# A change to a kernel

A Trainium2 kernel in raw Bass. Each change is traced through the code before it is run; then its result is given, and at the end why.

## The inputs

From the reference program:

~~~python
kernel_name = 'mk_adaln_d2_jaxref_r4_48ee40'
~~~

The reference program's inputs, by name, type and shape:

~~~text
L0_attn_x: float32 [4, 1024, 256]
L0_attn_w_qkv: float32 [768, 256]
L0_attn_w_conv1: float32 [256]
L0_ffn_Wr: float32 [48, 256]
L0_ffn_W1: float32 [48, 4, 256, 256]
L0_ffn_b1: float32 [48, 4, 256]
L0_ffn_W2: float32 [48, 4, 256, 64]
L0_ffn_b2: float32 [48, 4, 64]
L0_c: float32 [4, 256]
L0_wmod: float32 [256, 1536]
L1_attn_Wq: float32 [256, 16, 64]
L1_attn_Wk: float32 [256, 16, 64]
L1_attn_Wv: float32 [256, 16, 64]
L1_attn_Wo: float32 [16, 64, 256]
L1_attn_proj: float32 [64, 64]
L1_attn_W1: float32 [256, 1024]
L1_attn_b1: float32 [1024]
L1_attn_W2: float32 [1024, 256]
L1_attn_b2: float32 [256]
L1_attn_ln1_g: float32 [256]
L1_attn_ln1_b: float32 [256]
L1_attn_ln2_g: float32 [256]
L1_attn_ln2_b: float32 [256]
L1_ffn_W1: float32 [256, 1024]
L1_ffn_b1: float32 [1024]
L1_ffn_quantum_phases: float32 [1024]
L1_ffn_quantum_weights_real: float32 [1024]
L1_ffn_quantum_weights_imag: float32 [1024]
L1_ffn_W2: float32 [1024, 256]
L1_ffn_b2: float32 [256]
L1_c: float32 [4, 256]
L1_wmod: float32 [256, 1536]
~~~

## The kernel

This version passes the check below. Parts that the changes do not touch are left out, as marked.

~~~python
from contextlib import ExitStack
import concourse.bass as bass
from concourse import mybir
ALU = mybir.AluOpType
ACT = mybir.ActivationFunctionType
AX = mybir.AxisListType
F32 = mybir.dt.float32
F32R = mybir.dt.float32r
I32 = mybir.dt.int32
U32 = mybir.dt.uint32
P = 128
B, N, D = 4, 1024, 256
T = B * N
NT = T // P
TB = N // P
KD = D // P
G = 4
GT = G * P
NG = NT // G
E, S, M = 48, 4, 256
KS = D // S
CAP = int(1.5 * T / E)
H, DH, MF = 16, 64, 64
HD = H * DH
CH = HD // P
DFF = 1024
CF = DFF // P
# ... lines 28 to 32 left out
SA, CA, GA, SB, CB, GB = range(6)
# ... lines 34 to 36 left out
class Steps:
    def __init__(self, eng, sem, base=0):
        self.eng, self.sem, self.base, self.n = eng, sem, base, 0
    def start(self, base):
        self.base, self.n = base, 0
    def mark(self, ins):
        self.n += 1
        ins.then_inc(self.sem, 1)
    def sync(self):
        self.eng.wait_ge(self.sem, self.base + self.n)
    def __call__(self, ins):
        self.mark(ins)
# ... lines 49 to 54 left out
    def sb(self, name, shape, dt=F32):
        return self.ctx.enter_context(self.nc.sbuf_tensor(name, shape, dt))
    def ps(self, name, shape, dt=F32):
        return self.ctx.enter_context(self.nc.psum_tensor(name, shape, dt))
    def sem(self, name):
        handle = self.nc.alloc_semaphore(name=name)
        self.signals.append(handle)
        return handle
# ... lines 63 to 66 left out
def layer_norm_stats(v, mv_spare, st, mv, var, tiles, x_tile, eps, var_ready):
    for j in range(tiles):
        v.mark(v.eng.bn_stats(st[:, j, :], x_tile(j)))
    v.sync()
    v.eng.memset(mv_spare[:], 0.0)
    for j in range(tiles):
        v.mark(v.eng.bn_aggr(mv[:, j, :], st[:, j, :]))
    v.sync()
    v.eng.tensor_scalar(var[:, 0:tiles], mv[:, 0:tiles, 1], eps, None, ALU.add).then_inc(var_ready, 1)
# ... lines 76 to 82 stand in the diff
        c_rows = t.sb("c_rows", [B, 2, D])
        c_exp, cT = t.sb("c_exp", [P, 2, KD, B]), t.sb("cT", [P, 2, KD, B])
        wmod, rows = t.sb("wmod", [P, 2, KD, 6 * D]), t.sb("rows", [B, 2, 6, D])
# ... lines 86 to 92 stand in the diff
        st, mv, var, rstd = t.sb("st0", [P, TB, 6]), t.sb("mv0", [P, NT, 2]), t.sb("var0", [P, NT]), t.sb("rstd0", [P, NT])
        pT, probe, sums = t.sb("pT", [P, KD]), t.sb("probe", [P, KD, 2 * B]), t.sb("probe_sums", [P, 2 * B])
        dot, moved, coef, pair = t.sb("dot", [P, NT]), t.sb("moved", [P, NT]), t.sb("coef", [P, NT]), t.sb("pair", [P, 2, NT])
# ... lines 96 to 98 left out
        tok_inv = t.sb("tok_inv", [P, NT])
        ring, wide, mix_ps = t.ps("front_ring", [P, 3, 512]), t.ps("front_wide", [P, B, D]), t.ps("front_mix", [P, 512])
        tiny, tiny2 = t.ps("front_tiny", [P, 512]), t.ps("front_tiny2", [P, 512])
        mod = g.modb[:].rearrange("p b (s d) -> p b s d", s=6)
        gain, shift = g.modT[:, GAIN_A], g.modT[:, SHIFT_A]
        by_batch = lambda ap: ap.rearrange("p (b j) -> p b j", b=B)
# ... lines 105 to 118 stand in the diff
        w_turned, w_copied, probe_done, probed, sum_done = (mk.sem("f_w_turned"), mk.sem("w_copied"), mk.sem("probe_done"), mk.sem("probed"),
                                                            mk.sem("probe_sum_done"))
        x_turned, xT_ready, dots_done, var_ready, rstd_ready = (mk.sem("x_turned"), mk.sem("f_xT_ready"), mk.sem("dots_done"), mk.sem("f_var"),
# ... lines 122 to 126 left out
        value_probe_done, value_probed, sum2_done, dots2_done = (mk.sem("value_probe_done"), mk.sem("value_probed"), mk.sem("value_sum_done"),
                                                                 mk.sem("dots2_done"))
# ... lines 129 to 134 left out
        rows_done, rows_copied, rows_ready, rows_out, gate_in = mk.sem("rows_done"), mk.sem("rows_copied"), mk.sem("rows_ready"), mk.sem("rows_out"), mk.sem("f_gate_in")
        own = mk.sem("front_dve")
        with nc.Block() as block:
            @block.sync
            def _(sp):
# ... lines 140 to 150 stand in the diff
                for s in (GA, GB):
                    sp.dma_start(mod[:, :, s, :], g.mod_dram[0].rearrange("b (s d) -> b s d", s=6)[:, s, :].partition_broadcast(P)).then_inc(gate_in, 16)
                sp.wait_ge(zeroed, 4)
                for part in g.expert_sums:
                    for i in range(4):
                        sp.dma_start(part.rearrange("(i p r) d -> i p (r d)", i=4, p=P)[i], zero[:]).then_inc(zero_out, 16)
# ... lines 157 to 161 left out
            def _(act):
# ... lines 163 to 166 left out
                act.wait_ge(c_turned, 1)
                act.activation(c_exp[:].rearrange("p l k b -> p (l k b)"), C_T, ACT.Exp, scale=-1.0).then_inc(c_exped, 1)
# ... lines 169 to 187 stand in the diff
                act.activation(mix[:], mix_ps[0:B, 0:D], ACT.Copy).then_inc(mix_copied, 1)
                act.wait_ge(small_in, 32)
            @block.gpsimd
            def _(pool):
# ... lines 192 to 204 left out
                for b in range(B):
                    tiles = slice(b * TB, (b + 1) * TB)
                    pool.wait_ge(var_ready, b + 1)
                    rsqrt_rows(pool, rstd[:, tiles], var[:, tiles], g.minus_half, TB, rstd_ready)
                for l in range(2):
                    gate, gains, size_l, sign_l = rows[:, l, GA::3, :], rows[:, l, CA::3, :], size[:, l], sign[:, l]
                    step = lambda n: pool.wait_ge(gates_step, 5 * l + n)
                    pool.wait_ge(rows_copied, l + 1)
# ... lines 213 to 225 left out
            def _(dve):
                v = Steps(dve, own)
                def statistics(b):
# ... lines 229 to 241 stand in the diff
                            else:
# ... lines 243 to 271 stand in the diff
                v.mark(dve.tensor_tensor(probe[:, :, 0:B], gain, every, ALU.mult))
# ... lines 273 to 288 stand in the diff
                dve.sem_inc(coef_ready, 1)
                v(dve.tensor_tensor(pair[:, 0, :], coef[:], mv[:, :, 0], ALU.mult))
                dve.sem_inc(pair_ready, 1)
                row_sums()
                v(dve.tensor_tensor(g.tok[:], pair[:, 1, :], pair[:, 1, :], ALU.subtract))
                dve.sem_inc(tok_ready, 1)
                dve.wait_ge(all_done, 1)
                v(dve.tensor_reduce(totals[:], ALL.rearrange("p (s j) -> p s j", j=TB), AX.X, ALU.add))
                v(dve.scalar_tensor_tensor(offset[:], shift, float(D) ** -0.5, per_half(totals[:, B:2 * B]), ALU.mult, ALU.mult))
                dve.wait_ge(mix_turned, 1)
                v(dve.tensor_tensor(mixT[:], halves(MIX), per_half(totals[:, 0:B]), ALU.subtract))
                v(dve.tensor_tensor(mixT[:], mixT[:], gain, ALU.mult))
# ... lines 301 to 303 left out
                v(dve.reduce_max(small[:, 0:1], wide[0:B, 0, :], AX.X))
# ... lines 305 to 311 left out
                v(dve.tensor_copy(attnT[:], halves(ATTN)))
                dve.sem_inc(attnT_ready, 1)
                dve.wait_ge(value_probe_done, 1)
                v.mark(dve.tensor_tensor(probe[:, :, 0:B], gain, halves(VALUE), ALU.mult))
# ... lines 316 to 328 stand in the diff
                dve.wait_ge(peak_turned, 1)
                v(dve.reduce_max(peak_row[:], PEAK_T, AX.X))
# ... lines 331 to 333 left out
                v(dve.tensor_tensor(by_batch(dot[:]), by_batch(dot[:]), per_tile(PEAKS), ALU.add))
# ... lines 335 to 343 left out
                v(dve.reciprocal(tok_inv[:], g.tok[:]))
                v(dve.tensor_tensor(g.tok[:], g.tok[:], tok_inv[:], ALU.mult))
                dve.wait_ge(all2_done, 1)
                v(dve.tensor_reduce(totals[:], ALL2.rearrange("p (s j) -> p s j", j=TB), AX.X, ALU.add))
                v.mark(dve.reciprocal(inv[:], totals[:, B:2 * B]))
                v.mark(dve.tensor_tensor(offset[:], shift, per_half(totals[:, B:2 * B]), ALU.mult))
                dve.wait_ge(mix_turned, 2)
                v(dve.tensor_tensor(mixT[:], halves(MIX2), per_half(totals[:, 0:B]), ALU.subtract))
                v(dve.tensor_tensor(mixT[:], mixT[:], gain, ALU.mult))
                v(dve.tensor_tensor(mixT[:], mixT[:], offset[:], ALU.add))
                v(dve.tensor_tensor(mixT[:], mixT[:], per_half(inv[:]), ALU.mult))
                for k in range(KD):
# ... lines 356 to 364 stand in the diff
                    pe.wait_ge(x_in[n // 2], 16)
                    for k in range(KD):
                        u = KD * n + k
                        if u >= 2:
                            pe.wait_ge(xT_ready, u - 1)
# ... lines 370 to 377 stand in the diff
                    return last
                def sum_of(out, parts):
                    for i, part in enumerate(parts):
# ... lines 381 to 390 stand in the diff
                    pe.wait_ge(mix_copied, n)
# ... lines 392 to 403 stand in the diff
                                         start=(k == 0), stop=(k == KD - 1))
                    if n == 2:
                        last.then_inc(rows_done, 1)
                pe.wait_ge(ident_done, 2)
                pe.wait_ge(c_in, 32)
                for l in range(2):
                    for k in range(KD):
                        i = (l * KD + k) * B
                        last = pe.transpose(C_T[:, i:i + B], c_rows[:, l, k * P:(k + 1) * P], g.ident[0:B, 0:B])
                last.then_inc(c_turned, 1)
                pe.wait_ge(w_in, 32)
                for i in range(2):
                    for k in range(KD):
                        for j in range(KD):
                            last = pe.transpose(wide[:, 2 * i + k, j * P:(j + 1) * P], wqkv[:, 2 + 2 * i + j, k * P:(k + 1) * P], g.ident[:])
                last.then_inc(w_turned, 1)
                for i in range(KD):
                    for k in range(KD):
                        last = pe.matmul(PROBE[:, i:i + 1], wqkv[:, k, i * P:(i + 1) * P], wconv[:, k:k + 1], start=(k == 0), stop=(k == KD - 1))
# ... lines 423 to 466 stand in the diff
                        last = pe.matmul(VALUE[:, i * B:(i + 1) * B], wqkv[:, 4 + k, i * P:(i + 1) * P], attnT[:, k, :],
                                         start=(k == 0), stop=(k == KD - 1))
# ... lines 469 to 491 stand in the diff
TOP = 8
def expert_choice(nc, mk, g, a):
    HALF = T // 2
    LOW = 64
    ROWS = LOW + E
    with ExitStack() as ctx:
# ... lines 498 to 503 left out
        weight = t.sb("weight", [P, E])
# ... lines 505 to 507 left out
        mod = g.modb[:].rearrange("p b (s d) -> p b s d", s=6)
# ... lines 509 to 512 left out
        with ExitStack() as c2:
            r = Maker(nc, c2)
            logits = r.sb("logits", [ROWS, HALF])
            with ExitStack() as c3:
                t = Maker(nc, c3)
                z, hg = t.sb("z", [P, 2, G, D]), t.sb("hg", [P, 2, G, D])
                hT = t.sb("hT", [P, 2, KD, GT])
                wrT = t.sb("wrT", [P, KD, E])
                st, mv, var, rstd, shift = (t.sb("st1", [P, G, 6]), t.sb("mv1", [P, 2, G, 2]), t.sb("var1", [P, 2, G]), t.sb("rstd1", [P, 2, G]),
                                            t.sb("shift1", [P, 2, G]))
                tp, lp, back = t.ps("tp1", [P, 2, KD, GT]), t.ps("lp1", [P, 2, GT]), t.ps("back1", [P, G, D])
# ... lines 524 to 527 left out
                logits_done, logits_out, wrT_done, wrT_copied = (mk.sem("ec_logits"), mk.sem("ec_logits_out"), mk.sem("ec_wrT"),
                                                                 mk.sem("ec_wrT_copied"))
                h_out = [mk.sem("ec_h_out0"), mk.sem("ec_h_out1")]
                part = lambda n: slice(LOW * (n // (NG // 2)), LOW * (n // (NG // 2)) + E)
                with nc.Block() as block:
# ... lines 533 to 549 left out
                    def _(dve):
                        v = Steps(dve, own)
                        def update(n):
                            for j in range(n * G, (n + 1) * G):
                                row = g.x[:, j, :]
                                v.mark(dve.scalar_tensor_tensor(row, g.gated[:, n // 2, :], g.tok[:, j:j + 1], row, ALU.mult, ALU.add))
                            v.sync()
                        def statistics(n):
                            if n >= 2:
                                dve.wait_ge(z_ready, n - 1)
                            layer_norm_stats(v, g.spare, st, mv[:, n % 2], var[:, n % 2], G, lambda j: g.x[:, n * G + j, :], LN_EPS, var_ready)
# ... lines 561 to 563 left out
                        def logits_copy(n):
                            dve.wait_ge(logits_done, n + 1)
# ... lines 566 to 581 stand in the diff
                        def normalise(n):
                            act.wait_ge(shift_ready, n + 1)
                            if n >= 2:
                                act.wait_ge(turned, n - 1)
                            for j in range(G):
                                last = act.activation(z[:, n % 2, j, :], g.x[:, n * G + j, :], ACT.Identity, scale=rstd[:, n % 2, j:j + 1],
                                                      bias=shift[:, n % 2, j:j + 1])
                            last.then_inc(z_ready, 1)
                        def modulate(n):
                            act.wait_ge(turned, n + 1)
                            if n >= 2:
                                act.wait_ge(logits_done, n - 1)
                            for k in range(KD):
                                last = act.activation(hT[:, n % 2, k, :], tp[:, n % 2, k, :], ACT.Identity,
                                                      scale=g.modT[:, GAIN_B, k, n // 2:n // 2 + 1], bias=g.modT[:, SHIFT_B, k, n // 2:n // 2 + 1])
# ... lines 597 to 602 left out
                        act.wait_ge(wrT_done, 1)
                        act.activation(wrT[:], lp[:, 0, 0:KD * E].rearrange("p (k e) -> p k e", k=KD), ACT.Copy).then_inc(wrT_copied, 1)
# ... lines 605 to 614 stand in the diff
                        rows(NG - 1)
                    @block.tensor
                    def _(pe):
                        for k in range(KD):
                            pe.transpose(lp[:, 0, k * E:(k + 1) * E], g.wr[:, k * P:(k + 1) * P], g.ident[0:E, 0:E])
                            for i in range(2):
                                last = pe.transpose(tp[:, 1, 0, (2 * k + i) * 2 * E:(2 * k + i + 1) * 2 * E],
# ... lines 622 to 627 stand in the diff
                                pe.wait_ge(hT_ready, n - 1)
                            for c in range(KD):
# ... lines 630 to 635 stand in the diff
                            for j in range(G):
                                for c in range(KD):
                                    last = pe.transpose(back[:, j, c * P:(c + 1) * P], hT[:, n % 2, c, j * P:(j + 1) * P], g.ident[:])
# ... lines 639 to 647 stand in the diff
                at = t.sb("at", [ROWS, CAP], U32)
                at_f = t.sb("at_f", [ROWS, CAP])
# ... lines 650 to 666 left out
                with nc.Block() as block:
                    @block.sync
                    def _(sp):
                        for e in range(RING):
                            load_expert(sp, e, e)
                        sp.dma_start(mod[:, :, 0:GB, :], g.mod_dram[1].rearrange("b (s d) -> b s d", s=6)[:, 0:GB, :].partition_broadcast(P)).then_inc(mod_in, 16)
                        sp.dma_start(g.b1_elu[:], columns(a["L1_attn_b1"]), allow_slow_non_contiguous=True).then_inc(cols_in, 16)
                        for i, name in enumerate(("ln1_g", "ln1_b")):
                            sp.dma_start(g.ln1_col[:, i, :], columns(a[f"L1_attn_{name}"]), allow_slow_non_contiguous=True).then_inc(cols_in, 16)
                        mod_columns = g.mod_dram[1].rearrange("b (s k p) -> s k p b", s=6, k=KD)
                        for k in range(KD):
                            sp.dma_start(g.gain_col[:, k, :], mod_columns[CB, k], allow_slow_non_contiguous=True).then_inc(cols_in, 16)
                            sp.dma_start(g.shift_col[:, k, :], mod_columns[SB, k], allow_slow_non_contiguous=True).then_inc(cols_in, 16)
                        for i, name in enumerate(("b1", "quantum_phases", "quantum_weights_real", "quantum_weights_imag")):
# ... lines 681 to 725 left out
                    def _(act):
# ... lines 727 to 730 left out
                        for i in range(2):
                            at = slice(i * DH, (i + 1) * DH)
# ... lines 733 to 802 left out
        with ExitStack() as c2:
# ... lines 804 to 807 left out
            xT = t.sb("xT", [P, 2, KD, P])
# ... lines 809 to 827 left out
            with nc.Block() as block:
# ... lines 829 to 836 left out
                def _(pool):
# ... lines 838 to 871 left out
                    for done in added:
                        pool.wait_ge(done, 16 * (E // 2))
                @block.scalar
                def _(act):
                    def x_copy(e, q):
                        act.wait_ge(turned, e + 2)
                        act.activation(xT[:, q % 2], x_ps[:, q % 2, 0:D].rearrange("p (k n) -> p k n", k=KD), ACT.Copy).then_inc(xT_ready, 1)
# ... lines 879 to 881 left out
                    def weigh(e, q):
                        act.wait_ge(y_biased, e + 1)
                        act.wait_ge(y_free, e + 1)
                        act.activation(y[:, q % 2, :], biased_y[:, q % 2, :], ACT.Copy, scale=weight[:, bass.ds(e, 1)]).then_inc(y_ready, 1)
# ... lines 886 to 972 left out
def performer_keys(nc, mk, g, a, f):
    use, order = key_ring_order()
    with ExitStack() as ctx:
        t = Maker(nc, ctx)
        mod = g.modb[:].rearrange("p b (s d) -> p b s d", s=6)
        hk = t.sb("hk", [P, KV_RING, G, D])
        hT, w, dash = f.hT, f.w, f.wide
# ... lines 980 to 984 left out
        acc, ring = t.ps("k_acc", [P, KD, HD]), t.ps("k_ring", [P, 2, HD])
# ... lines 986 to 1001 left out
        with nc.Block() as block:
# ... lines 1003 to 1059 left out
            def _(dve):
# ... lines 1061 to 1071 left out
                def statistics(n):
                    tile = lambda j: g.x[:, n * G + j, :]
                    layer_norm_stats(v, g.spare, st, mv, var, G, tile, LN_EPS, var_ready)
                def rows(n):
# ... lines 1076 to 1082 left out
                    dve.tensor_tensor(h, h, mod[:, b:b + 1, SA, :].to_broadcast([P, G, D]), ALU.add).then_inc(h_ready, 1)
                def turned_low(n):
                    dve.wait_ge(turn_high, n + 1)
                    part = [x[:, n % 2] for x in hT]
# ... lines 1087 to 1179 left out
            def _(act):
# ... lines 1181 to 1216 left out
                act.wait_ge(dash_done, NT)
# ... lines 1218 to 1221 left out
            def _(pe):
# ... lines 1223 to 1238 left out
                def project(kind, i, done):
# ... lines 1240 to 1243 left out
                    project_tile(pe, slot(u), [x[:, n % 2] for x in hT], w[0 if kind == "key" else 1], i % G).then_inc(done, 1)
# ... lines 1245 to 1299 left out
def performer_queries(nc, mk, g, a, f):
    use, order = query_ring_order()
    with ExitStack() as ctx:
        t = Maker(nc, ctx)
        mod = g.modb[:].rearrange("p b (s d) -> p b s d", s=6)
        HQ = 3
        hq = t.sb("hq", [P, HQ, G, D])
        hT, w = f.hT, f.w
# ... lines 1308 to 1314 left out
        ring, turn_ps, out_ps = t.ps("q_ring", [P, 2, HD]), t.ps("q_turn_ps", [P, CH, P]), t.ps("q_out_ps", [P, 2, 512])
# ... lines 1316 to 1327 left out
        own, gate_in = mk.sem("q_dve"), mk.sem("gate_in")
        freed = {"turn": turn_low, "query": squared, "dash": shifted, "kv": kv_ready, "out": kv_out_ready}
        by_head = lambda ap: ap.rearrange("p (h m) -> p h m", h=H)
        with nc.Block() as block:
            @block.sync
            def _(sp):
# ... lines 1334 to 1339 left out
                for b in range(B):
                    sp.dma_start(mod[:, b, SA, :], a["L1_attn_ln2_b"].partition_broadcast(P)).then_inc(ln2_b_in, 16)
                for n in (1, 0, 2):
                    load(n)
                sp.dma_start(mod[:, :, GB, :], g.mod_dram[1].rearrange("b (s d) -> b s d", s=6)[:, GB, :].partition_broadcast(P)).then_inc(gate_in, 16)
                sp.wait_ge(gate_in, 16)
# ... lines 1346 to 1353 left out
            def _(pool):
                pool.wait_ge(ln2_b_in, 16 * B)
                pool.tensor_tensor(mod[:, :, SA, :], mod[:, :, GA, :], mod[:, :, SA, :], ALU.mult).then_inc(x_shift, 1)
# ... lines 1357 to 1361 left out
            def _(dve):
                v = Steps(dve, own)
                def turned_low(n):
                    part = [x[:, n % 2] for x in hT]
# ... lines 1366 to 1368 left out
                def scale_sums(b):
                    for k in range(KD):
                        part = f.sums[:, b, k, :]
                        dve.tensor_scalar(part, part, alpha[:, b:b + 1], eps_sum[:, b, k:k + 1], ALU.mult, ALU.add).then_inc(scaled, 1)
# ... lines 1373 to 1385 left out
                def normalise(i):
                    row = e[:, i % 3, :]
                    dve.wait_ge(exp_done, i + 1)
                    v.sync()
                    v(dve.scalar_tensor_tensor(prod.rearrange("p (i d) -> p i d", i=B), row.rearrange("p (i d) -> p i d", i=B), KERN_EPS,
                                               f.ksum(i // TB), ALU.add, ALU.mult))
                    v(dve.tensor_reduce(total[:], by_head(prod), AX.X, ALU.add))
                    v(dve.reciprocal(inv[:], total[:]))
                    dve.scalar_tensor_tensor(by_head(row), by_head(row), KERN_EPS, inv[:].unsqueeze(2).to_broadcast([P, H, MF]),
                                             ALU.add, ALU.mult).then_inc(normed, 1)
                def finish(i):
# ... lines 1397 to 1399 left out
                    row = hq[:, i // G % HQ, i % G, :]
                    dve.tensor_tensor(row, out_ps[:, i % 2, 0:D], row, ALU.add).then_inc(finished, 1)
# ... lines 1402 to 1425 left out
            def _(act):
                def turned_high(n):
                    act.wait_ge(turned, n)
                    act.activation(hT[0][:, n % 2], slot(use["turn", n]).rearrange("p (k n) -> p k n", k=KD), ACT.Copy).then_inc(turn_high, 1)
# ... lines 1430 to 1471 left out
            def _(pe):
# ... lines 1473 to 1485 left out
                def project(kind, i, done):
# ... lines 1487 to 1490 left out
                    project_tile(pe, slot(u), [x[:, n % 2] for x in hT], w[0 if kind == "query" else 1], i % G).then_inc(done, 1)
# ... lines 1492 to 1498 left out
                def outputs(i):
                    pe.wait_ge(crossed_out, i + 1)
                    pe.wait_ge(kv_out_ready, 2 * (i // TB) + 2)
# ... lines 1502 to 1545 left out
def performer(nc, mk, g, a):
    with ExitStack() as ctx:
# ... lines 1548 to 1554 left out
        f.hT = (t.sb("hT_hi", [P, 2, KD, GT], F32R), t.sb("hT_lo", [P, 2, KD, GT], F32R))
        f.wide = t.sb("wide_rows", [P, 2, G, HD])
        f.peak, f.h_sum = t.sb("key_peak", [P, B]), t.sb("key_h_sum", [P, NG, KD])
        two = t.sb("key_totals", [P, 2, B, D])
        mod = g.modb[:].rearrange("p b (s d) -> p b s d", s=6)
# ... lines 1560 to 1563 left out
RINGS = 6
HALVES = 2 * G
PAIRS = G // 2
# ... lines 1567 to 1576 left out
def networks(nc, mk, g, a, y_dram, out):
# ... lines 1578 to 1585 left out
    with ExitStack() as ctx:
        t = Maker(nc, ctx)
        mod = g.modb[:].rearrange("p b (s d) -> p b s d", s=6)
        gain, b2_gate, gate = mod[:, :, CA, :], mod[:, :, SA, :], mod[:, :, GB, :]
# ... lines 1590 to 1596 left out
        first = t.sb("ff_first", [P, 2, GT])
# ... lines 1598 to 1605 left out
        part = t.sb("ff_part", [P, 2, CF])
        b1, offset, angle = t.sb("ff_b1", [P, CF, B]), t.sb("ff_offset", [P, CF, B]), t.sb("ff_angle", [P, CF, B])
        b2 = t.sb("ff_b2", [P, 1, D])
        ring, down = t.ps("ff_ring", [P, RINGS, GT]), t.ps("ff_down", [P, PAIRS, 2, D])
# ... lines 1610 to 1626 left out
        with nc.Block() as block:
# ... lines 1628 to 1652 left out
            def _(act):
# ... lines 1654 to 1656 left out
                def normalise(n):
                    act.wait_ge(shift_ready, n + 1)
                    if n >= 2:
                        act.wait_ge(full, turn_use(n - 2, KD - 1) + 1)
                    for j in range(G):
                        source = rows[:, n % 2, j, :] if is_elu(n) else g.x[:, (n - NG) * G + j, :]
                        last = act.activation(rows[:, n % 2, j, :], source, ACT.Identity, scale=rstd[:, j:j + 1], bias=shift[:, j:j + 1])
                    last.then_inc(rows_ready, 1)
# ... lines 1665 to 1693 left out
                for n in range(ITEMS):
                    if n == NG:
                        act.wait_ge(angles, 1)
                        act.activation(wav[:, SINE, :], part[:, 0, :], ACT.Sin, scale=FULL)
                        act.activation(wav[:, COSINE, :], part[:, 1, :], ACT.Sin, scale=FULL).then_inc(sines, 1)
# ... lines 1699 to 1973 left out
        mk = Maker(nc, ctx)
# ... lines 1975 to 1989 left out
            g.modT, g.gated, g.tok = w.sb("modT", [P, 4, KD, B]), w.sb("gated", [P, B, D]), w.sb("tok", [P, NT])
# ... lines 1991 to 2015 left out
~~~

## The check

Each version is built for the chip and then run in the instruction-level simulator with its race detector on. The run must end, and the outputs must be finite and agree with the reference within bounds. A version can fail by a data race, a semaphore race, a deadlock, NaN or inf, wrong values, a read of memory that it has not written, or a refusal by the build. The simulator fills memory that was never written with NaN and refuses most reads of bytes that still belong to an earlier tile.

## Change 1, to the kernel above

~~~diff
--- before.py
+++ after.py
@@ -76,7 +76,7 @@
 def rsqrt_rows(pool, rstd, var, minus_half, tiles, rstd_ready):
     pool.tensor_tensor(rstd[:, 0:tiles], var[:, 0:tiles], minus_half[:, 0:tiles], ALU.pow).then_inc(rstd_ready, 1)
 SHIFT_A, GAIN_A, SHIFT_B, GAIN_B = range(4)
-PE_TILES = 2 * TB
+FIRST_TILES, SECOND_TILES, FRONT_UPDATES = 2 * TB, 3 * TB // 2, 2 * G
 def front(nc, mk, g, a):
     with ExitStack() as ctx:
         t = Maker(nc, ctx)
@@ -86,7 +86,7 @@
         size, sign = t.sb("size", [B, 2, 2, D]), t.sb("sign", [B, 2, 2, D])
         wqkv, wconv = t.sb("f_wqkv", [P, 6, D]), t.sb("f_wconv", [P, KD])
         wT = t.sb("wkvT", [P, 2, KD, D])
-        xT = t.sb("front_xT", [P, KD, PE_TILES * P])
+        xT = t.sb("front_xT", [P, KD, FIRST_TILES * P])
         eye, masked, mix = t.sb("eye_b", [P, B, B]), t.sb("masked", [P, NT, B]), t.sb("mix", [B, D])
         spread, junk, sums_x = t.sb("probe_spread", [P, KD, B, P]), t.sb("junk", [P, D]), t.sb("sums_x", [P, B, D])
         zero = t.sb("f_zero", [P, 2048])
@@ -105,14 +105,15 @@
         per_tile = lambda ap: ap.unsqueeze(2).to_broadcast([P, B, TB])
         per_half = lambda ap: ap.unsqueeze(1).to_broadcast([P, KD, B])
         halves = lambda ap: ap.rearrange("p (k b) -> p k b", k=KD)
-        C_T, MOD_T, SUM, ALL, ATTN, SUM2, PEAK_T, PEAKS, ALL2 = (tiny[:, 0:16], tiny[:, 16:48], tiny[:, 48:56], tiny[:, 64:128], tiny[:, 128:136],
+        C_T, MODT_A, SUM, ALL, ATTN, SUM2, PEAK_T, PEAKS, ALL2 = (tiny[:, 0:16], tiny[:, 16:32], tiny[:, 48:56], tiny[:, 64:128], tiny[:, 128:136],
                                                                  tiny[:, 136:144], tiny[0:B, 144:272], tiny[:, 272:276], tiny[:, 288:352])
-        PROBE, DOT, MIX, VALUE, DOT2, MIX2 = (tiny2[:, 0:2], tiny2[:, 32:32 + PE_TILES], tiny2[:, 64:72], tiny2[:, 72:80], tiny2[:, 96:96 + PE_TILES],
+        PROBE, DOT, MIX, VALUE, DOT2, MIX2 = (tiny2[:, 0:2], tiny2[:, 32:32 + FIRST_TILES], tiny2[:, 64:72], tiny2[:, 72:80], tiny2[:, 96:96 + SECOND_TILES],
                                               tiny2[:, 128:136])
         c_in, w_in, small_in, wmod_in = mk.sem("c_in"), mk.sem("w_in"), mk.sem("small_in"), [mk.sem("wmod_in0"), mk.sem("wmod_in1")]
         x_in = [mk.sem(f"x_in{b}") for b in range(B)]
         spread1_ready, wide_probe_done, mix_copied, mix_turned = (mk.sem("spread1_ready"), mk.sem("wide_probe_done"), mk.sem("mix_copied"),
                                                                   mk.sem("mix_turned"))
+        modT_b_done, modT_b_copied, first_done = mk.sem("modT_b_done"), mk.sem("modT_b_copied"), mk.sem("first_values_done")
         gates_step, sums_x_ready = mk.sem("gates_step"), mk.sem("sums_x_ready")
         zeroed, ident_done, zero_out = mk.sem("zeroed"), mk.sem("ident_done"), mk.sem("zero_out")
         c_turned, c_exped, c_ready, modT_done = mk.sem("c_turned"), mk.sem("c_exped"), mk.sem("c_ready"), mk.sem("modT_done")
@@ -140,11 +141,12 @@
                 sp.dma_start(c_rows[:, 0, :], a["L0_c"]).then_inc(c_in, 16)
                 sp.dma_start(c_rows[:, 1, :], a["L1_c"]).then_inc(c_in, 16)
                 source = a["L0_attn_x"].rearrange("b (t p) d -> b p t d", p=P)
+                weight = [a[f"L{l}_wmod"].rearrange("(k p) n -> p k n", p=P) for l in range(2)]
+                sp.dma_start(wmod[:, 0, :, 0:2 * D], weight[0][:, :, 0:2 * D]).then_inc(wmod_in[0], 16)
                 for b in range(B):
-                    if b == 2:
-                        sp.dma_start(wmod[:, 0], a["L0_wmod"].rearrange("(k p) n -> p k n", p=P)).then_inc(wmod_in[0], 16)
                     sp.dma_start(g.x[:, b * TB:(b + 1) * TB, :], source[b]).then_inc(x_in[b], 16)
-                sp.dma_start(wmod[:, 1], a["L1_wmod"].rearrange("(k p) n -> p k n", p=P)).then_inc(wmod_in[1], 16)
+                sp.dma_start(wmod[:, 0, :, 2 * D:], weight[0][:, :, 2 * D:]).then_inc(wmod_in[0], 16)
+                sp.dma_start(wmod[:, 1], weight[1]).then_inc(wmod_in[1], 16)
                 sp.wait_ge(rows_ready, 1)
                 sp.dma_start(g.mod_dram[0], rows[:, 0].rearrange("b s d -> b (s d)")).then_inc(rows_out, 16)
                 sp.wait_ge(rows_out, 16)
@@ -169,19 +171,21 @@
                 act.wait_ge(w_turned, 1)
                 for i in range(2):
                     act.activation(wT[:, i], wide[:, 2 * i:2 * i + 2, :], ACT.Copy).then_inc(w_copied, 1)
-                for u in range(KD * PE_TILES // G):
+                for u in range(KD * FIRST_TILES // G):
                     n, k = u // KD, u % KD
                     act.wait_ge(x_turned, u + 1)
                     act.activation(xT[:, k, n * GT:(n + 1) * GT], ring[:, u % 2, :], ACT.Copy).then_inc(xT_ready, 1)
-                for l in range(2):
+                def rows_of(l):
                     act.wait_ge(rows_done, l + 1)
                     act.activation(rows[:, l].rearrange("b s d -> b (s d)"), ring[0:B].rearrange("b i n -> b (i n)"), ACT.Copy).then_inc(rows_copied, 1)
+                rows_of(0)
                 act.wait_ge(mix_done, 1)
                 act.activation(mix[:], mix_ps[0:B, 0:D], ACT.Copy).then_inc(mix_copied, 1)
                 act.wait_ge(tok_ready, 1)
                 act.activation(g.tok[:], g.tok[:], ACT.Exp).then_inc(tok_exp, 1)
                 act.wait_ge(keys_neg, 1)
                 act.activation(keys[:], wide[0:B, 0, :], ACT.Exp, bias=small[:, 1:2], accum_out=small[:, 2:3]).then_inc(keys_exp, 1)
+                rows_of(1)
                 act.wait_ge(shifted, 1)
                 act.activation(pair[:, 1, :], dot[:], ACT.Exp).then_inc(score_exp, 1)
                 act.wait_ge(mix2_done, 1)
@@ -229,13 +233,14 @@
                     tiles = slice(b * TB, (b + 1) * TB)
                     dve.wait_ge(x_in[b], 16)
                     layer_norm_stats(v, g.spare, st, mv[:, tiles], var[:, tiles], TB, lambda j: g.x[:, b * TB + j, :], LN_EPS, var_ready)
-                def row_dots(b):
-                    for i in range(b * TB, (b + 1) * TB):
+                def row_dots(tiles):
+                    for i in tiles:
+                        b = i // TB
                         v.mark(dve.scalar_tensor_tensor(junk[:], g.x[:, i, :], 1.0, wide[:, b, :], ALU.mult, ALU.mult, accum_out=dot[:, i:i + 1]))
                         v.sync()
                 def row_sums():
                     for j in range(TB):
-                        for b in range(PE_TILES // TB, B):
+                        for b in range(FIRST_TILES // TB, B):
                             i = b * TB + j
                             if j == 0:
                                 v.mark(dve.tensor_scalar(sums_x[:, b, :], g.x[:, i, :], coef[:, i:i + 1], None, ALU.mult))
@@ -243,29 +248,27 @@
                                 v.mark(dve.scalar_tensor_tensor(sums_x[:, b, :], g.x[:, i, :], coef[:, i:i + 1], sums_x[:, b, :], ALU.mult, ALU.add))
                         v.sync()
                     dve.sem_inc(sums_x_ready, 1)
-                def spread_probe():
-                    for b in range(PE_TILES // TB, B):
+                def spread_probe(first):
+                    for b in range(first, B):
                         v.mark(dve.tensor_copy(spread[:, :, b, :], probe[:, :, b:b + 1].to_broadcast([P, KD, P])))
                     v.sync()
                     dve.sem_inc(spread1_ready, 1)
                 def mask():
                     v(dve.tensor_tensor(masked[:].rearrange("p (b j) c -> p b j c", b=B), by_batch(coef[:]).unsqueeze(3).to_broadcast([P, B, TB, B]),
                                         eye[:].unsqueeze(2).to_broadcast([P, B, TB, B]), ALU.mult))
-                def token_dots(products, done):
+                def token_dots(products, done, tiles):
                     v(dve.tensor_tensor(by_batch(moved[:]), by_batch(mv[:, :, 0]), per_tile(sums[:, 0:B]), ALU.mult))
                     dve.wait_ge(done, 1)
-                    v(dve.tensor_copy(dot[:, 0:PE_TILES], products))
+                    v(dve.tensor_copy(dot[:, 0:tiles], products))
                     v(dve.tensor_tensor(moved[:], dot[:], moved[:], ALU.subtract))
                     v(dve.tensor_tensor(moved[:], moved[:], rstd[:], ALU.mult))
                 dve.wait_ge(c_exped, 1)
                 v(dve.tensor_scalar(c_exp[:], c_exp[:], 1.0, None, ALU.add))
                 v(dve.reciprocal(c_exp[:], c_exp[:]))
                 dve.tensor_tensor(cT[:].rearrange("p l k b -> p (l k b)"), C_T, c_exp[:].rearrange("p l k b -> p (l k b)"), ALU.mult).then_inc(c_ready, 1)
-                statistics(0)
-                statistics(1)
                 dve.wait_ge(modT_done, 1)
-                v(dve.tensor_copy(g.modT[:].rearrange("p s k b -> p (s k b)"), MOD_T))
-                v(dve.tensor_scalar(g.modT[:, GAIN_A::2], g.modT[:, GAIN_A::2], 1.0, None, ALU.add))
+                v(dve.tensor_copy(g.modT[:, 0:2].rearrange("p s k b -> p (s k b)"), MODT_A))
+                v(dve.tensor_scalar(gain, gain, 1.0, None, ALU.add))
                 dve.wait_ge(probe_done, 1)
                 v(dve.tensor_copy(pT[:], PROBE))
                 every = pT[:].unsqueeze(2).to_broadcast([P, KD, B])
@@ -273,16 +276,16 @@
                 v.mark(dve.tensor_tensor(probe[:, :, B:2 * B], shift, every, ALU.mult))
                 v.sync()
                 dve.sem_inc(probed, 1)
-                spread_probe()
-                statistics(2)
-                dve.wait_ge(wide_probe_done, 1)
-                row_dots(2)
-                statistics(3)
-                row_dots(3)
+                spread_probe(FIRST_TILES // TB)
+                for b in range(B):
+                    statistics(b)
+                    if b * TB >= FIRST_TILES:
+                        dve.wait_ge(wide_probe_done, 1)
+                        row_dots(range(b * TB, (b + 1) * TB))
                 dve.wait_ge(sum_done, 1)
                 v(dve.tensor_copy(sums[:], SUM))
                 dve.wait_ge(rstd_ready, B)
-                token_dots(DOT, dots_done)
+                token_dots(DOT, dots_done, FIRST_TILES)
                 v(dve.tensor_tensor(by_batch(pair[:, 1, :]), by_batch(moved[:]), per_tile(sums[:, B:2 * B]), ALU.add))
                 v(dve.tensor_tensor(coef[:], pair[:, 1, :], rstd[:], ALU.mult))
                 mask()
@@ -316,13 +319,12 @@
                 v.mark(dve.tensor_tensor(probe[:, :, B:2 * B], shift, halves(VALUE), ALU.mult))
                 v.sync()
                 dve.sem_inc(value_probed, 1)
-                spread_probe()
+                spread_probe(SECOND_TILES // TB)
                 dve.wait_ge(wide_probe_done, 2)
-                row_dots(2)
-                row_dots(3)
+                row_dots(range(SECOND_TILES, NT))
                 dve.wait_ge(sum2_done, 1)
                 v(dve.tensor_copy(sums[:], SUM2))
-                token_dots(DOT2, dots2_done)
+                token_dots(DOT2, dots2_done, SECOND_TILES)
                 v(dve.tensor_tensor(by_batch(dot[:]), by_batch(moved[:]), per_tile(sums[:, B:2 * B]), ALU.add))
                 v(dve.tensor_reduce(peak[:], by_batch(dot[:]), AX.X, ALU.max))
                 dve.sem_inc(peak_ready, 1)
@@ -356,9 +358,18 @@
                     v.mark(dve.tensor_copy(spread[:, k], mixT[:, k, :].unsqueeze(2).to_broadcast([P, B, P])))
                 v.sync()
                 dve.sem_inc(spread_ready, 1)
+                dve.wait_ge(modT_b_done, 1)
+                v(dve.tensor_copy(g.modT[:, 2:4].rearrange("p s k b -> p (s k b)"), ring[:, 0, 0:2 * KD * B]))
+                v(dve.tensor_scalar(g.modT[:, GAIN_B], g.modT[:, GAIN_B], 1.0, None, ALU.add))
+                dve.wait_ge(gate_in, 32)
+                dve.wait_ge(first_done, 1)
+                v(dve.tensor_tensor(g.gated[:, 0:2, :], wide[:, 0:2, :], mod[:, 0:2, GA, :], ALU.mult))
+                for j in range(FRONT_UPDATES):
+                    row = g.x[:, j, :]
+                    v.mark(dve.scalar_tensor_tensor(row, g.gated[:, j // TB, :], g.tok[:, j:j + 1], row, ALU.mult, ALU.add))
                 dve.wait_ge(value_done, 1)
-                dve.wait_ge(gate_in, 32)
-                v(dve.tensor_tensor(g.gated[:], wide[:], mod[:, :, GA, :], ALU.mult))
+                v.mark(dve.tensor_tensor(g.gated[:, 2:4, :], wide[:, 2:4, :], mod[:, 2:4, GA, :], ALU.mult))
+                v.sync()
             @block.tensor
             def _(pe):
                 def turn_x(n):
@@ -370,8 +381,8 @@
                         for j in range(G):
                             last = pe.transpose(ring[:, u % 2, j * P:(j + 1) * P], g.x[:, n * G + j, k * P:(k + 1) * P], g.ident[:])
                         last.then_inc(x_turned, 1)
-                def dots(out, n):
-                    for i in range(n * G, (n + 1) * G):
+                def dots(out, tiles):
+                    for i in tiles:
                         for k in range(KD):
                             last = pe.matmul(out[:, i:i + 1], xT[:, k, i * P:(i + 1) * P], probe[:, k, i // TB:i // TB + 1],
                                              start=(k == 0), stop=(k == KD - 1))
@@ -381,10 +392,10 @@
                         last = pe.matmul(out, g.ones[:], part, start=(i == 0), stop=(i == len(parts) - 1))
                     return last
                 def mix_rows(n, done):
-                    for i in range(PE_TILES):
+                    for i in range(FIRST_TILES):
                         pe.matmul(mix_ps[0:B, 0:D], masked[:, i, :], g.x[:, i, :], start=(i == 0), stop=False)
                     pe.wait_ge(sums_x_ready, n)
-                    for b in range(PE_TILES // TB, B):
+                    for b in range(FIRST_TILES // TB, B):
                         last = pe.matmul(mix_ps[0:B, 0:D], eye[:, b, :], sums_x[:, b, :], start=False, stop=(b == B - 1))
                     last.then_inc(done, 1)
                 def turn_mix(n, out):
@@ -392,12 +403,20 @@
                     for k in range(KD):
                         last = pe.transpose(out[:, k * B:(k + 1) * B], mix[:, k * P:(k + 1) * P], g.ident[0:B, 0:B])
                     last.then_inc(mix_turned, 1)
-                def wide_probe(n):
+                def wide_probe(n, first):
                     pe.wait_ge(spread1_ready, n)
-                    for b in range(PE_TILES // TB, B):
+                    for b in range(first, B):
                         for k in range(KD):
                             last = pe.matmul(wide[:, b, k * P:(k + 1) * P], spread[:, k, b, :], g.ident[:], start=True, stop=True)
                     last.then_inc(wide_probe_done, 1)
+                def modulation(sections, out):
+                    for i, s in enumerate(sections):
+                        for c in range(KD):
+                            for k in range(KD):
+                                at = (i * KD + c) * B
+                                last = pe.matmul(out[:, at:at + B], wmod[:, 0, k, s * D + c * P:s * D + (c + 1) * P], cT[:, 0, k, :],
+                                                 start=(k == 0), stop=(k == KD - 1))
+                    return last
                 def mod_rows(l, n):
                     for k in range(KD):
                         last = pe.matmul(ring[0:B, n, :], cT[:, l, k, :], wmod[:, l, k, n * 512:(n + 1) * 512],
@@ -423,44 +442,40 @@
                 last.then_inc(probe_done, 1)
                 pe.wait_ge(c_ready, 1)
                 pe.wait_ge(wmod_in[0], 16)
-                for i, s in enumerate((SA, CA, SB, CB)):
-                    for c in range(KD):
-                        for k in range(KD):
-                            at = (i * KD + c) * B
-                            last = pe.matmul(MOD_T[:, at:at + B], wmod[:, 0, k, s * D + c * P:s * D + (c + 1) * P], cT[:, 0, k, :],
-                                             start=(k == 0), stop=(k == KD - 1))
-                last.then_inc(modT_done, 1)
+                modulation((SA, CA), MODT_A).then_inc(modT_done, 1)
                 turn_x(0)
                 turn_x(1)
-                turn_x(2)
                 pe.wait_ge(probed, 1)
                 sum_of(SUM, [probe[:, k, :] for k in range(KD)]).then_inc(sum_done, 1)
                 pe.wait_ge(w_copied, 2)
-                wide_probe(1)
-                turn_x(3)
-                for n in range(PE_TILES // G):
+                wide_probe(1, FIRST_TILES // TB)
+                for n in range(FIRST_TILES // G):
+                    if n >= 2:
+                        turn_x(n)
                     pe.wait_ge(xT_ready, KD * (n + 1))
-                    last = dots(DOT, n)
+                    last = dots(DOT, range(n * G, (n + 1) * G))
                 last.then_inc(dots_done, 1)
-                for l in range(2):
-                    pe.wait_ge(wmod_in[l], 16)
-                    if l:
-                        pe.wait_ge(rows_copied, 1)
-                    for n in range(3):
-                        mod_rows(l, n)
+                pe.wait_ge(wmod_in[0], 32)
+                for n in range(3):
+                    mod_rows(0, n)
                 pe.wait_ge(coef_ready, 1)
                 pe.wait_ge(pair_ready, 1)
                 sum_of(ALL, [pair[:].rearrange("p i n -> p (i n)")]).then_inc(all_done, 1)
                 mix_rows(1, mix_done)
                 turn_mix(1, MIX)
+                pe.wait_ge(wmod_in[1], 16)
+                pe.wait_ge(rows_copied, 1)
+                mod_rows(1, 0)
                 pe.wait_ge(mixT_ready, 1)
                 for k in range(KD):
                     last = pe.matmul(wide[0:B, 0, :], mixT[:, k, :], wT[:, 0, k, :], start=(k == 0), stop=(k == KD - 1))
                 last.then_inc(keys_done, 1)
+                mod_rows(1, 1)
                 pe.wait_ge(attn_ready, 1)
                 for k in range(KD):
                     last = pe.transpose(ATTN[:, k * B:(k + 1) * B], keys[:, k * P:(k + 1) * P], g.ident[0:B, 0:B])
                 last.then_inc(attn_turned, 1)
+                mod_rows(1, 2)
                 pe.wait_ge(attnT_ready, 1)
                 for i in range(KD):
                     for k in range(KD):
@@ -469,23 +484,26 @@
                 last.then_inc(value_probe_done, 1)
                 pe.wait_ge(value_probed, 1)
                 sum_of(SUM2, [probe[:, k, :] for k in range(KD)]).then_inc(sum2_done, 1)
-                wide_probe(2)
-                for n in range(PE_TILES // G):
-                    last = dots(DOT2, n)
-                last.then_inc(dots2_done, 1)
+                wide_probe(2, SECOND_TILES // TB)
+                dots(DOT2, range(SECOND_TILES)).then_inc(dots2_done, 1)
                 pe.wait_ge(peak_ready, 1)
                 pe.transpose(PEAK_T, peak[:], g.ident[:]).then_inc(peak_turned, 1)
                 pe.wait_ge(diag_ready, 1)
                 pe.matmul(PEAKS, g.ones[0:B, :], peak_diag[:], start=True, stop=True).then_inc(peaks_done, 1)
+                pe.wait_ge(rows_copied, 2)
+                modulation((SB,), ring[:, 0, 0:KD * B])
                 pe.wait_ge(coef2_ready, 1)
                 pe.wait_ge(pair2_ready, 1)
                 sum_of(ALL2, [pair[:].rearrange("p i n -> p (i n)")]).then_inc(all2_done, 1)
                 mix_rows(2, mix2_done)
                 turn_mix(2, MIX2)
+                modulation((CB,), ring[:, 0, KD * B:2 * KD * B]).then_inc(modT_b_done, 1)
                 pe.wait_ge(spread_ready, 1)
                 for b in range(B):
                     for k in range(KD):
                         last = pe.matmul(wide[:, b, :], spread[:, k, b, :], wT[:, 1, k, :], start=(k == 0), stop=(k == KD - 1))
+                    if b == 1:
+                        last.then_inc(first_done, 1)
                 last.then_inc(value_done, 1)
         mk.clear_signals()
 RING = 8
@@ -566,16 +584,16 @@
                             if n == 0:
                                 dve.wait_ge(blank, 1)
                             dve.tensor_copy(logits[part(n), n % (NG // 2) * GT:(n % (NG // 2) + 1) * GT], lp[part(n), n % 2, :]).then_inc(logits_out, 1)
-                        update(0)
                         statistics(0)
                         for n in range(NG):
-                            if n + 1 < NG:
+                            if FRONT_UPDATES // G <= n + 1 < NG:
                                 update(n + 1)
                             shift_of(n)
                             if n + 1 < NG:
                                 statistics(n + 1)
-                            if n:
-                                logits_copy(n - 1)
+                            if n >= 2:
+                                logits_copy(n - 2)
+                        logits_copy(NG - 2)
                         logits_copy(NG - 1)
                     @block.scalar
                     def _(act):
@@ -605,10 +623,8 @@
                         act.activation(b1T[:].rearrange("p (i r) k -> p k i r", i=2),
                                        tp[:, 1, 0, 0:2 * 2 * 2 * E].rearrange("p (k i r) -> p k i r", k=KD, i=2),
                                        ACT.Copy).then_inc(wrT_copied, 1)
-                        normalise(0)
                         for n in range(NG):
-                            if n + 1 < NG:
-                                normalise(n + 1)
+                            normalise(n)
                             if n:
                                 rows(n - 1)
                             modulate(n)
@@ -622,6 +638,10 @@
                                                     g.b1_rows[:, i, k::KD], g.ident[0:2 * E, 0:2 * E])
                         last.then_inc(wrT_done, 1)
                         pe.wait_ge(wrT_copied, 2)
+                        def half_logits(n, c):
+                            last = pe.matmul(lp[part(n), n % 2, :], wrT[:, c, :], hT[:, n % 2, c, :], start=(c == 0), stop=(c == KD - 1))
+                            if c == KD - 1:
+                                last.then_inc(logits_done, 1)
                         for n in range(NG):
                             pe.wait_ge(z_ready, n + 1)
                             if n >= 2:
@@ -630,6 +650,8 @@
                                 for j in range(G):
                                     last = pe.transpose(tp[:, n % 2, c, j * P:(j + 1) * P], z[:, n % 2, j, c * P:(c + 1) * P], g.ident[:])
                             last.then_inc(turned, 1)
+                            if n:
+                                half_logits(n - 1, 1)
                             pe.wait_ge(hT_ready, n + 1)
                             if n:
                                 pe.wait_ge(h_ready, n)
@@ -639,9 +661,8 @@
                             last.then_inc(back_done, 1)
                             if n >= 2:
                                 pe.wait_ge(logits_out, n - 1)
-                            for c in range(KD):
-                                last = pe.matmul(lp[part(n), n % 2, :], wrT[:, c, :], hT[:, n % 2, c, :], start=(c == 0), stop=(c == KD - 1))
-                            last.then_inc(logits_done, 1)
+                            half_logits(n, 0)
+                        half_logits(NG - 1, 1)
             with ExitStack() as c3:
                 t = Maker(nc, c3)
                 top = t.sb("top", [ROWS, CAP])
~~~

### Trace

1. Hunks in order.
 - Constants: PE_TILES (16) becomes FIRST_TILES=16, SECOND_TILES=12, FRONT_UPDATES=8. xT keeps its shape.
 - PSUM names: MODT_A is tiny[:,16:32]; DOT2 is tiny2[:,96:108]. New semaphores are modT_b_done, modT_b_copied and first_done.
 - SP: the load of wmod[:,0] is split in two, both on wmod_in[0]. The x loads sit between them.
 - ACT: rows_of(0) stays; rows_of(1) moves behind keys.
 - DVE: row_dots, spread_probe and token_dots take ranges; statistics moves after the probe; modT is copied in two halves; 8 rows of g.x are updated in front.
 - PE: modulation is split, mod_rows(1,·) interleaved, wide_probe given a first batch, first_done added.
 - expert_choice: update(0) and update(1) go, normalise runs without lookahead, logits are split into halves and copied one trip later.

2. SP queue. The order is `sp.dma_start(wmod[:, 0, :, 0:2 * D], ...).then_inc(wmod_in[0], 16)`, four x loads on x_in[0..3], `sp.dma_start(wmod[:, 0, :, 2 * D:], ...).then_inc(wmod_in[0], 16)`, then wmod[:,1]. No wait is printed between them. PE first executes `pe.wait_ge(wmod_in[0], 16)`, then modulation reads columns 0:512, and much later executes `pe.wait_ge(wmod_in[0], 32)`.
 Can the 16 be met by anything but the first DMA? The second DMA's issue waits on nothing PE or DVE does, so it may be in flight before PE's first wait passes. The Trainium skill's DMA page says that up to 16 engines each post their own +1, that completion is not FIFO per issuing engine, and that two in-flight DMAs sharing one semaphore let a partial threshold be met by the later one's increments. For instance, 15 from the first and 1 from the second make 16 while one engine's share of columns 0:512 is missing.
 Does something else order them? x_in[0] is awaited only in turn_x(0), after modulation. c_ready concerns c_rows. Nothing closes it: the wait at 16 has two possible sets of increments. The wait at 32 is sound because it is the sum of both.

3. Other printed shared semaphores, for contrast. c_in carries two DMAs and is awaited at 32. gate_in carries two and is awaited at 32. rows_out is awaited at 16 right after its first DMA on SP itself, before a later one is issued. Before the change, wmod_in[0] carried one DMA, so its wait at 16 was the full count. The partial wait is therefore new.

4. tiny and ring. MODT_A has 2 sections * 2 * 4 = 16 columns, so 16:32 fits. DVE reads MODT_A before `probed`, and PE writes SUM into the same bank only after `pe.wait_ge(probed, 1)`. turn_x(0) and turn_x(1) write ring only. turn_x(2) has u=4 and waits xT_ready 3; turn_x(3) ends at u=7 with xT_ready 6; the last dots wait 8. mod_rows(0,·) starts after 8, so ACT has finished with ring banks 0 and 1.

5. Layer 1 rows. `pe.wait_ge(rows_copied, 1)` precedes mod_rows(1,0), which protects all three banks. ACT reaches rows_of(1) after keys_exp; PE's mod_rows(1,2) follows attn_ready, which follows keys_exp. Neither depends on ACT's next step, so there is no cycle here. modulation((SB,)) waits rows_copied 2 before rewriting ring bank 0. SB and CB fill columns 0:8 and 8:16, each closed accumulation before the next starts; DVE reads 16 columns after modT_b_done. The indices match SHIFT_B=2, GAIN_B=3.

6. The second probe. SECOND_TILES//TB = 1, so spread and wide cover b=1,2,3, and row_dots(range(12,32)) uses b=1 for 12..15, then 2, then 3. DOT2 supplies 0..11. wide bank 0 held keys; those reads end before attnT_ready. Every dot column has a writer. MIX2 at 128 lies beyond 108.

7. Front update. first_done is attached to the b=1 matmul, so wide[:,0:2] (2 KiB, one bank) is complete while PE writes the other bank; `front_wide` is 4 KiB and the front PSUM tensors total 3+2+1+1+1=8 banks. Does PE still read g.x[:,0:8]? mix_rows(2) precedes turn_mix(2), and DVE has waited mix_turned 2. g.tok is normalised earlier through `v(...)`. The 8 marks and the last gated product end in `v.sync()`.

8. expert_choice. Trip n=0 skips update(1); n=1 runs update(2), n=6 runs update(7), so groups 0 and 1 are updated only in front. PE trip 0 issues half_logits(0,0); trip 1 issues half_logits(0,1), then half_logits(1,0) in the other bank. Trip 2 issues half_logits(1,1), then waits logits_out 1, which logits_copy(0) on DVE's trip 2 supplies once logits_done reaches 1, already given on PE's trip 1. ACT's modulate(2) waits logits_done 1 before reusing hT[0]. statistics(3) waits z_ready 2, met by normalise(1). Last: half_logits(7,1) after the loop gives logits_done 8 for logits_copy(7). The open group in one lp bank meets no other start in that bank. No cycle is found.

9. Weighing. The later rearrangements are ordered by printed waits. The one open place is `pe.wait_ge(wmod_in[0], 16)` with two unordered DMAs raising wmod_in[0]. It is the first new wait PE meets, and the ambiguity exists in the program whichever DMA finishes first; stale or missing weight data would be its consequence. The forecast is that the check reports a semaphore race on wmod_in[0]. A pass remains possible only if the detector treats the two loads on one queue as ordered.

Verdict before the run: it fails with a semaphore race (chance of passing: 15 in 100).

### Result

The version failed with a semaphore race.

~~~text
SemaphoreRace: PE (I-571) waits for semaphore $103 wmod_in0 >= 16, which can be met by SP (I-54) (incremented it to 16) and also by SP (I-59) (incremented it to 32): on hardware the wait may pass after either.
~~~

## Trying a fix

Step 2 found this fault: I-54 is likely the load of columns `0:2 * D` and I-59 that of `2 * D:`, both raising `wmod_in0`, on which PE's I-571 waits for 16. The second load needs its own semaphore; the unused `modT_b_copied` gives up its place.

~~~diff
--- before.py
+++ after.py
@@ -114,5 +114,5 @@
         spread1_ready, wide_probe_done, mix_copied, mix_turned = (mk.sem("spread1_ready"), mk.sem("wide_probe_done"), mk.sem("mix_copied"),
                                                                   mk.sem("mix_turned"))
-        modT_b_done, modT_b_copied, first_done = mk.sem("modT_b_done"), mk.sem("modT_b_copied"), mk.sem("first_values_done")
+        modT_b_done, wmod_rest_in, first_done = mk.sem("modT_b_done"), mk.sem("wmod_rest_in"), mk.sem("first_values_done")
         gates_step, sums_x_ready = mk.sem("gates_step"), mk.sem("sums_x_ready")
         zeroed, ident_done, zero_out = mk.sem("zeroed"), mk.sem("ident_done"), mk.sem("zero_out")
@@ -146,5 +146,5 @@
                 for b in range(B):
                     sp.dma_start(g.x[:, b * TB:(b + 1) * TB, :], source[b]).then_inc(x_in[b], 16)
-                sp.dma_start(wmod[:, 0, :, 2 * D:], weight[0][:, :, 2 * D:]).then_inc(wmod_in[0], 16)
+                sp.dma_start(wmod[:, 0, :, 2 * D:], weight[0][:, :, 2 * D:]).then_inc(wmod_rest_in, 16)
                 sp.dma_start(wmod[:, 1], weight[1]).then_inc(wmod_in[1], 16)
                 sp.wait_ge(rows_ready, 1)
@@ -456,5 +456,5 @@
                     last = dots(DOT, range(n * G, (n + 1) * G))
                 last.then_inc(dots_done, 1)
-                pe.wait_ge(wmod_in[0], 32)
+                pe.wait_ge(wmod_rest_in, 16)
                 for n in range(3):
                     mod_rows(0, n)
~~~

Each wait at 16 now counts one whole load: `wmod_in[0]` covers the `SA` and `CA` columns, and `wmod_rest_in` precedes `mod_rows(0, n)` and both later modulations. PE has passed both waits before any read of the full row. The semaphore count is unchanged and `mk.sem` registers the new name for clearing. The remaining risk is a second fault in the reordered front or the split logits, which the first message could have hidden; the printed waits there appear sufficient. Chance of passing: 80 in 100.

The patched version passed the check.

The run confirms the cause: with a semaphore per load, the check finds no race and no second fault; the patched version was not run on a chip. The patch cures the fault and adds no wait. It gives up no overlap, only the unused name `modT_b_copied`. Waiting for 32 before the first `modulation` would also close the race, but would hold it behind the second load.

## Why change 1 failed

A wait for a count proves that one load has landed only if the count is the full sum of all loads that can supply part of it. The Trainium skill's DMA page gives the reason: engines finish independently and each posts its own +1, so two loads can fill a threshold between them. Before the change one DMA raised this semaphore, and 16 was its full count.

Results on a chip could be wrong: the page reports stale data observed on trn2 in one test program with such sharing. How often it would happen here, with four loads between, was not measured.

The trace in hindsight. Step 2 decided it, by the true cause. Two statements are false. Step 2 says "x_in[0] is awaited only in turn_x(0)": `turn_x(1)` waits for it too (`n // 2` is 0), and so does DVE's `statistics(0)`. Neither precedes the first modulation on PE, so the conclusion stands. Step 9 calls the 16 wait "the first new wait PE meets": that line is unchanged context, and only the second increment behind it is new. Step 5's "attn_ready, which follows keys_exp" rests on left-out lines. The patched version's pass shows that the rest of the rearrangement, which steps 4 to 8 follow, meets this check; it settles nothing about the chip.

To carry over. When several DMA loads raise the same semaphore, as when one load is split, look for a wait at less than the sum while a later load may be in flight. Unless the later load was issued only after the earlier one was known to have landed, as by a wait for its full count, such a threshold does not show that the earlier load has landed, even on one issuing queue.
